# Two-layer recurrence: layer 0 cell state moved into PSUM with an SBUF copy for the next step, and layer 1's last state product issued before the input projections

A Trainium2 kernel in raw Bass, reviewed for correctness before it was run.

## The reference

~~~python
import numpy as np
import jax
import jax.numpy as jnp
def _softmax(x, axis=-1):
    return jax.nn.softmax(x, axis=axis)
def _gelu(x):
    return jax.nn.gelu(x, approximate=True)
def _silu(x):
    return jax.nn.silu(x)
def _sigmoid(x):
    return jax.nn.sigmoid(x)
def _layernorm(x, axis=-1, eps=1e-05):
    m = jnp.mean(x, axis=axis, keepdims=True)
    v = jnp.var(x, axis=axis, keepdims=True)
    return (x - m) / jnp.sqrt(v + eps)
def _scatter_add(tgt, idx, src, axis=0):
    return tgt.at[idx].add(src)
def _segment_sum(src, seg, n):
    return jax.ops.segment_sum(src, seg, n)
kernel_name = 'mk_cond_resid_d2_seqx_r8_c2f0b0'
def setup_inputs(seed: int=0):
    np.random.seed(seed)
    _w = jnp.asarray
    def _rec_inputs():
        import jax
        import jax.numpy as jnp
        _rk = jax.random.key(seed)
        x = -0.000125 + 0.9999 * jax.random.normal(jax.random.fold_in(_rk, 1), (32, 128, 128), jnp.float32)
        _lenS = 128 - jax.random.randint(jax.random.fold_in(_rk, 7), (32,), 0, max(1, 128 // 4) + 1, jnp.int32)
        _lenS2 = 128 - jax.random.randint(jax.random.fold_in(_rk, 8), (32,), 0, max(1, 128 // 4) + 1, jnp.int32)
        cond_1024 = -0.00493535 + 1.00056 * jax.random.normal(jax.random.fold_in(_rk, 11), (32, 128), jnp.float32)
        return (x, cond_1024)
    x, cond_1024 = _rec_inputs()
    def _L0_cond_setup():
        import jax, jax.numpy as jnp
        import numpy as np
        import math
        N, T, D, H = (64, 64, 128, 128)
        key = jax.random.key(seed)
        k1, k2, k3, k4 = jax.random.split(key, 4)
        x = jax.random.normal(k1, (N, T, D), dtype=jnp.float32)
        h0 = jax.random.normal(k2, (N, H), dtype=jnp.float32)
        Wx = jax.random.normal(k3, (D, 4 * H), dtype=jnp.float32) / math.sqrt(D)
        Wh = jax.random.normal(k4, (H, 4 * H), dtype=jnp.float32) / math.sqrt(H)
        b = jnp.zeros((4 * H,), dtype=jnp.float32)
        return {'x': x, 'h0': h0, 'Wx': Wx, 'Wh': Wh, 'b': b}
    _L0_cond_all = _L0_cond_setup()
    _L0_cond_in = {k: v for k, v in _L0_cond_all.items() if k in ('Wx', 'Wh', 'b')}
    del _L0_cond_all
    def _L1_cond_setup():
        import jax, jax.numpy as jnp
        from jax import lax
        import numpy as np
        B, T, U = (64, 64, 128)
        key = jax.random.key(seed)
        k1, k2, k3 = jax.random.split(key, 3)
        x = jax.random.normal(k1, (B, T, U), dtype=jnp.float32)
        h0 = jax.random.normal(k2, (B, U), dtype=jnp.float32)
        limit = float(np.sqrt(6.0 / (2 * U + 2 * U)))
        weight = jax.random.uniform(k3, (2 * U, 2 * U), minval=-limit, maxval=limit, dtype=jnp.float32)
        bias = jnp.zeros((2 * U,), dtype=jnp.float32)
        return {'x': x, 'h0': h0, 'weight': weight, 'bias': bias}
    _L1_cond_all = _L1_cond_setup()
    _L1_cond_in = {k: v for k, v in _L1_cond_all.items() if k in ('weight', 'bias')}
    del _L1_cond_all
    return {'x': x, 'cond_1024': cond_1024, 'L0_cond_Wx': _L0_cond_in['Wx'], 'L0_cond_Wh': _L0_cond_in['Wh'], 'L0_cond_b': _L0_cond_in['b'], 'L1_cond_weight': _L1_cond_in['weight'], 'L1_cond_bias': _L1_cond_in['bias']}
def reference(x, cond_1024, L0_cond_Wx, L0_cond_Wh, L0_cond_b, L1_cond_weight, L1_cond_bias):
    import jax
    import jax.numpy as jnp
    def _L0_cond_ref(x, h0, Wx, Wh, b):
        import jax, jax.numpy as jnp
        import numpy as np
        import math
        N, T, D, H = (64, 64, 128, 128)
        Hdim = h0.shape[1]
        xW = jnp.einsum('ntd,dg->ntg', x, Wx) + b
        def step(carry, xw_t):
            prev_h, prev_c = carry
            a = xw_t + prev_h @ Wh
            i = jax.nn.sigmoid(a[:, :Hdim])
            f = jax.nn.sigmoid(a[:, Hdim:2 * Hdim])
            o = jax.nn.sigmoid(a[:, 2 * Hdim:3 * Hdim])
            g = jnp.tanh(a[:, 3 * Hdim:])
            next_c = f * prev_c + i * g
            next_h = o * jnp.tanh(next_c)
            return ((next_h, next_c), next_h)
        c0 = jnp.zeros_like(h0)
        _, hs = jax.lax.scan(step, (h0, c0), jnp.swapaxes(xW, 0, 1))
        return jnp.swapaxes(hs, 0, 1)
    def _L1_cond_ref(x, h0, weight, bias):
        import jax, jax.numpy as jnp
        from jax import lax
        import numpy as np
        B, T, U = (64, 64, 128)
        units = h0.shape[-1]
        def step(h, xt):
            cell_inputs = jnp.concatenate([xt, h], axis=-1)
            m = cell_inputs @ weight + bias
            g_act = m[:, :units]
            c_act = m[:, units:]
            c = jnp.tanh(c_act)
            g = jax.nn.sigmoid(g_act + 1.0)
            h_new = g * h + (1.0 - g) * c
            return (h_new, h_new)
        xs = jnp.swapaxes(x, 0, 1)
        _, ys = lax.scan(step, h0, xs)
        return jnp.swapaxes(ys, 0, 1)
    x = x + _L0_cond_ref(x, cond_1024, L0_cond_Wx, L0_cond_Wh, L0_cond_b)
    x = x + _L1_cond_ref(x, cond_1024, L1_cond_weight, L1_cond_bias)
    return x
_drawn_inputs = setup_inputs
def setup_inputs(seed=0):
    import zlib
    import numpy as np
    out = dict(_drawn_inputs(seed))
    spreads = {'L0_cond_b': (0.0, 0.1), 'L1_cond_bias': (0.0, 0.1)}
    factors = {}
    for name, (base, spread) in spreads.items():
        noise = np.random.default_rng([zlib.crc32(name.encode()), seed]).standard_normal(out[name].shape)
        drawn = base * np.exp(spread * noise) if base else spread * noise
        out[name] = jnp.asarray(drawn.astype(out[name].dtype))
    for name, factor in factors.items():
        out[name] = (out[name] * factor).astype(out[name].dtype)
    return out
~~~

## The kernel before

This version passed the check below.

~~~python
import concourse.bass as bass
from concourse import mybir
from contextlib import ExitStack
F32 = mybir.dt.float32
F16 = mybir.dt.float16
BF16 = mybir.dt.bfloat16
ALU = mybir.AluOpType
ACT = mybir.ActivationFunctionType
P = 128
N = 32
T = 128
GS = 8
HS = GS // 2
GROUPS = T // GS
HALVES = T // HS
BODY = 2 * GS
SLOTS = BODY // HS
RING = 8
PARTS = 4
QUADRANT = 32
ONE_ROW = 3 * QUADRANT
GATE_I, GATE_F, GATE_O, GATE_G = range(4)
NG = 4
LIFT = 2048.0
def two_layer_recurrence(nc, xt, h_first, wx, wh, b, w1, out_t):
    xt_g = xt.rearrange("d (g c) -> g d c", g=GROUPS)
    xt_h = xt.rearrange("d (g c) -> g d c", g=HALVES)
    out_h = out_t.rearrange("d (g c) -> g d c", g=HALVES)
    ctx = ExitStack()
    with ctx:
        def sb(name, shape, dt=F32):
            return ctx.enter_context(nc.sbuf_tensor(name, shape, dt))
        def bank(name):
            return ctx.enter_context(nc.psum_tensor(name, [P, 512], F32))
        def sem(name):
            return ctx.enter_context(nc.semaphore(name))
        wx_s = sb("wx_s", [P, NG * P])
        wh_raw = sb("wh_raw", [P, NG * P])
        wh_rest = sb("wh_rest", [P, NG * P])
        wh_part = sb("wh_part", [P, 3, NG * P], BF16)
        w1_raw = sb("w1_raw", [P, 2, 2 * P])
        w1x_gate = sb("w1x_gate", [P, P])
        w1x_rest = sb("w1x_rest", [P, 2 * P])
        w1x_part = sb("w1x_part", [P, 3, 2 * P], BF16)
        w1h_rest = sb("w1h_rest", [P, 2 * P])
        w1h_part = sb("w1h_part", [P, 3, 2 * P], BF16)
        bias_rows = sb("bias_rows", [NG + 2, P])
        bias_rest = sb("bias_rest", [NG + 2, P])
        bias_lhs = sb("bias_lhs", [P, P], BF16)
        pick_sum = sb("pick_sum", [P, NG + 2])
        pick = sb("pick", [P, NG + 2], BF16)
        ident = sb("ident", [P, P])
        blank = sb("blank", [P, SLOTS])
        xT = sb("xT", [P, 2, GS * N])
        condT = sb("condT", [P, N])
        hT = sb("hT", [P, RING, N])
        h_high = sb("h_high", [P, PARTS, N], F16)
        h_low = sb("h_low", [P, PARTS, N], F16)
        scan_mul = sb("scan_mul", [P, N, 2])
        scan_add = sb("scan_add", [P, N, 2])
        cell = sb("cell", [P, N, 2])
        out_gate = sb("out_gate", [P, N])
        acts1 = sb("acts1", [P, 4, RING, N])
        pair1 = sb("pair1", [P, 2, N])
        u_rest = sb("u_rest", [P, 2, N])
        u_low = sb("u_low", [P, 2, N], BF16)
        x_add = sb("x_add", [P, SLOTS, HS * N])
        x1T = sb("x1T", [P, RING, N])
        outT = sb("outT", [P, SLOTS, HS * N])
        fo = [bank(f"fo_{i}") for i in range(2)]
        ig = [bank(f"ig_{i}") for i in range(2)]
        late_bank = bank("late_bank")
        forget, tanh_c = late_bank[:, 0:N], late_bank[:, N:2 * N]
        a1 = [bank(f"a1_{i}") for i in range(2)]
        x_in = [sem(f"x_in{i}") for i in range(2)]
        x_add_in = [sem(f"x_add_in{i}") for i in range(SLOTS)]
        cond_in, wx_in, wh_in, w1_in, b_in = sem("cond_in"), sem("wx_in"), sem("wh_in"), sem("w1_in"), sem("b_in")
        out_free = [sem(f"out_free{i}") for i in range(SLOTS)]
        ident_zero, ident_ready = sem("ident_zero"), sem("ident_ready")
        pick_step, pick_ready, bias_ready = sem("pick_step"), sem("pick_ready"), sem("bias_ready")
        blank_ready, cell_zero = sem("blank_ready"), sem("cell_zero")
        wh_split, w1_high, w1_split = sem("wh_split"), sem("w1_high"), sem("w1_split")
        x_projected = sem("x_projected")
        f_summed, g_summed, o_summed = sem("f_summed"), sem("g_summed"), sem("o_summed")
        f_ready, tanh_c_ready, cell_ready = sem("f_ready"), sem("tanh_c_ready"), sem("cell_ready")
        scan_in_ready = sem("scan_in_ready")
        high_ready, h_ready, low_ready = sem("high_ready"), sem("h_ready"), sem("low_ready")
        a1_summed, acts1_ready = sem("a1_summed"), sem("acts1_ready")
        pair1_ready = sem("pair1_ready")
        u_ready, u_rest_ready, u_low_ready = sem("u_ready"), sem("u_rest_ready"), sem("u_low_ready")
        x1_ready, out_ready = sem("x1_ready"), sem("out_ready")
        block = ctx.enter_context(nc.Block())
        def upper(ap):
            return ap.bitcast(BF16).rearrange("p (n two) -> p n two", two=2)[:, :, 1]
        def u_of(j):
            return acts1[:, 2, j % RING, :]
        def gate_bank(q, c):
            both = fo if q in (GATE_F, GATE_O) else ig
            first = q in (GATE_F, GATE_I)
            return both[c][:, 0:GS * N] if first else both[c][:, GS * N:2 * GS * N]
        def gate_step(q, j):
            k = j % GS
            return gate_bank(q, j // GS % 2)[:, k * N:(k + 1) * N]
        def a1_step(j):
            o = (j % GS) * 2 * N
            return a1[j // GS % 2][:, o:o + 2 * N]
        def schedule(eng, body):
            body(0, True, False)
            with eng.Fori(BODY, T - BODY, BODY) as s0:
                body(s0, False, False)
            body(T - BODY, False, True)
        @block.gpsimd
        def _(pool):
            nc.gpsimd.memset(ident[:, :], 0.0).then_inc(ident_zero, 1)
            pool.wait_ge(ident_zero, 1)
            nc.gpsimd.affine_select(out=ident[:, :], in_=ident[:, :], compare_op=ALU.not_equal, fill=1.0,
                                    base=0, pattern=[[-1, P]], channel_multiplier=1).then_inc(ident_ready, 1)
            pool.wait_ge(cond_in, 16)
            nc.gpsimd.tensor_scalar(u_of(RING - 1), condT[:, :], 2.0, None, ALU.mult).then_inc(u_ready, 1)
            pool.wait_ge(u_ready, 1)
            nc.gpsimd.tensor_tensor(u_rest[:, 1, :], u_of(RING - 1), upper(u_of(RING - 1)),
                                    ALU.subtract).then_inc(u_rest_ready, 1)
            pool.wait_ge(u_rest_ready, 1)
            nc.gpsimd.tensor_tensor(u_low[:, 1, :], u_rest[:, 1, :], upper(u_rest[:, 1, :]),
                                    ALU.subtract).then_inc(u_low_ready, 1)
            pool.wait_ge(w1_high, 1)
            nc.gpsimd.tensor_tensor(w1x_rest[:, :], w1x_rest[:, :], w1x_part[:, 0, :],
                                    ALU.subtract).then_inc(w1_split, 1)
            pool.wait_ge(w1_split, 1)
            nc.gpsimd.tensor_copy(w1x_part[:, 1, :], w1x_rest[:, :]).then_inc(w1_split, 1)
            pool.wait_ge(w1_split, 2)
            nc.gpsimd.tensor_tensor(w1x_part[:, 2, :], w1x_rest[:, :], w1x_part[:, 1, :],
                                    ALU.subtract).then_inc(w1_split, 1)
            pool.wait_ge(w1_high, 2)
            nc.gpsimd.tensor_tensor(w1h_rest[:, :], w1h_rest[:, :], w1h_part[:, 0, :],
                                    ALU.subtract).then_inc(w1_split, 1)
            pool.wait_ge(w1_split, 4)
            nc.gpsimd.tensor_copy(w1h_part[:, 1, :], w1h_rest[:, :]).then_inc(w1_split, 1)
            pool.wait_ge(w1_split, 5)
            nc.gpsimd.tensor_tensor(w1h_part[:, 2, :], w1h_rest[:, :], w1h_part[:, 1, :],
                                    ALU.subtract).then_inc(w1_split, 1)
        @block.sync
        def _(sp):
            def load_x(g, slot):
                sp.dma_start(xT[:, slot, :], xt_g[g]).then_inc(x_in[slot], 16)
            def load_add(h, slot):
                sp.dma_start(x_add[:, slot, :], xt_h[h]).then_inc(x_add_in[slot], 16)
            def store(h, slot):
                sp.wait_ge(out_ready, h + 1)
                sp.dma_start(out_h[h], outT[:, slot, :]).then_inc(out_free[slot], 16)
            load_x(0, 0)
            sp.dma_start(wx_s[:, :], wx).then_inc(wx_in, 16)
            sp.dma_start(w1_raw[:, :, :], w1.rearrange("(h k) n -> k h n", h=2)).then_inc(w1_in, 16)
            load_x(1, 1)
            for slot in range(SLOTS):
                load_add(slot, slot)
            sp.wait_ge(x_projected, 1)
            load_x(2, 0)
            def groups(g0, last):
                for c in range(2):
                    g = g0 + c
                    for half in range(2):
                        h, slot = 2 * g + half, 2 * c + half
                        if not last:
                            sp.wait_ge(x1_ready, h + 1)
                            load_add(h + SLOTS, slot)
                        if half == 0 and not (last or (last is None and c == 1)):
                            sp.wait_ge(x_projected, g + 2)
                            load_x(g + 3, 1 - c)
                        store(h, slot)
            groups(0, False)
            with sp.Fori(1, GROUPS // 2 - 2) as b0:
                groups(b0 * 2, False)
            groups(GROUPS - 4, None)
            groups(GROUPS - 2, True)
            for slot in range(SLOTS):
                sp.wait_ge(out_free[slot], 16 * (1 + HALVES // SLOTS))
        @block.tensor
        def _(pe):
            def project0(q, c, start):
                nc.tensor.matmul(gate_bank(q, c), wx_s[:, q * P:(q + 1) * P], xT[:, c, :],
                                 start=start, stop=False, skip_group_check=True)
            def project1(q, c):
                weights = w1x_gate[:, :] if q == 0 else w1_raw[:, 0, P:2 * P]
                return nc.tensor.matmul(a1[c][:, :].rearrange("p (t g n) -> p t g n", t=GS, g=2)[:, :, q, :],
                                        weights, xT[:, c, :].rearrange("p (t n) -> p t n", t=GS),
                                        start=q == 0, stop=False, skip_group_check=True)
            def bias0(qs, c):
                both, step = (fo, GATE_O - GATE_F) if qs == (GATE_F, GATE_O) else (ig, GATE_G - GATE_I)
                to = both[c][:, :].rearrange("p (q n) -> p q n", q=2)
                row = pick[:, qs[0]:qs[1] + 1:step].unsqueeze(2).to_broadcast([P, 2, GS * N])
                nc.tensor.matmul(to, bias_lhs[:, :], row, start=False, stop=False, skip_group_check=True)
            def bias1(c):
                nc.tensor.matmul(a1[c][:, :].rearrange("p (t g n) -> p t g n", t=GS, g=2), bias_lhs[:, :],
                                 pick[:, NG:NG + 2].unsqueeze(1).unsqueeze(3).to_broadcast([P, GS, 2, N]),
                                 start=False, stop=False, skip_group_check=True)
            def first_state(q, done=None):
                mm = nc.tensor.matmul(gate_step(q, 0), wh_raw[:, q * P:(q + 1) * P], condT[:, :],
                                      start=False, stop=True, skip_group_check=True)
                if done is not None:
                    mm.then_inc(done, 1)
            def high(q, j):
                for w in range(3):
                    nc.tensor.matmul(gate_step(q, j), wh_part[:, w, q * P:(q + 1) * P], h_high[:, (j - 1) % PARTS, :],
                                     start=False, stop=False, skip_group_check=True)
            def low(q, j, done=None):
                for w in range(2):
                    mm = nc.tensor.matmul(gate_step(q, j), wh_part[:, w, q * P:(q + 1) * P],
                                          h_low[:, (j - 1) % PARTS, :], start=False, stop=w == 1,
                                          skip_group_check=True)
                if done is not None:
                    mm.then_inc(done, 1)
            def layer1_input(j):
                for q in range(2):
                    to = a1_step(j)[:, q * N:(q + 1) * N]
                    for w in range(3):
                        nc.tensor.matmul(to, w1x_part[:, w, q * P:(q + 1) * P], h_high[:, j % PARTS, :],
                                         start=False, stop=False, skip_group_check=True)
                    for w in range(2):
                        nc.tensor.matmul(to, w1x_part[:, w, q * P:(q + 1) * P], h_low[:, j % PARTS, :],
                                         start=False, stop=False, skip_group_check=True)
            def layer1_state(j, parts, moving):
                for q in range(2):
                    for w in range(parts):
                        mm = nc.tensor.matmul(a1_step(j)[:, q * N:(q + 1) * N], w1h_part[:, w, q * P:(q + 1) * P],
                                              moving, start=False, stop=parts == 1, skip_group_check=True)
                return mm
            def layer1_high(r, j):
                pe.wait_ge(u_ready, r + 1)
                layer1_state(j, 3, upper(u_of(j - 1)))
            def layer1_rest(r, j):
                pe.wait_ge(u_rest_ready, r + 1)
                layer1_state(j, 2, upper(u_rest[:, (j - 1) % 2, :]))
            def layer1_low(r, j):
                pe.wait_ge(u_low_ready, r + 1)
                layer1_state(j, 1, u_low[:, (j - 1) % 2, :]).then_inc(a1_summed, 1)
            pe.wait_ge(x_in[0], 16)
            pe.wait_ge(wx_in, 16)
            for q in (GATE_F, GATE_I, GATE_G, GATE_O):
                project0(q, 0, q in (GATE_F, GATE_I))
            pe.wait_ge(pick_ready, 1)
            pe.wait_ge(bias_ready, 1)
            for qs in ((GATE_F, GATE_O), (GATE_I, GATE_G)):
                bias0(qs, 0)
            pe.wait_ge(wh_in, 16)
            pe.wait_ge(cond_in, 16)
            def body(s0, first, last):
                for j in range(BODY):
                    s, m, k = s0 + j, j // GS, j % GS
                    other = (m + 1) % 2
                    more = not (last and m == 1)
                    r, l = s - 1, (j - 1) % BODY
                    if first and j == 0:
                        first_state(GATE_F, f_summed)
                        first_state(GATE_I)
                        first_state(GATE_G, g_summed)
                        pe.wait_ge(f_ready, 1)
                        first_state(GATE_O, o_summed)
                        pe.wait_ge(w1_high, 1)
                        project1(0, 0)
                        project1(1, 0).then_inc(x_projected, 1)
                        bias1(0)
                    else:
                        if first and j == 1:
                            pe.wait_ge(wh_split, 4)
                        pe.wait_ge(high_ready, s)
                        for q in (GATE_F, GATE_I, GATE_G, GATE_O):
                            high(q, j)
                        pe.wait_ge(low_ready, s)
                        low(GATE_F, j, f_summed)
                        low(GATE_I, j)
                        low(GATE_G, j, g_summed)
                        if first and j == 1:
                            pe.wait_ge(w1_split, 6)
                        else:
                            pe.wait_ge(acts1_ready, s - 1)
                        layer1_input(l)
                        layer1_high(r, l)
                        pe.wait_ge(f_ready, s + 1)
                        low(GATE_O, j, o_summed)
                        layer1_rest(r, l)
                    if more:
                        if k == 0:
                            pe.wait_ge(x_in[other], s0 + 16 * m + 16)
                            project0(GATE_F, other, True)
                        if k == 1:
                            project0(GATE_O, other, False)
                        if k == 2:
                            project0(GATE_I, other, True)
                        if k == 3:
                            project0(GATE_G, other, False)
                        if k == 4:
                            project1(0, other)
                        if k == 5:
                            project1(1, other).then_inc(x_projected, 1)
                        if k == 6:
                            bias0((GATE_F, GATE_O), other)
                        if k == 7:
                            bias0((GATE_I, GATE_G), other)
                            bias1(other)
                    if not (first and j == 0):
                        layer1_low(r, l)
            schedule(pe, body)
            pe.wait_ge(acts1_ready, T - 1)
            pe.wait_ge(low_ready, T)
            layer1_input(BODY - 1)
            layer1_high(T - 1, BODY - 1)
            layer1_rest(T - 1, BODY - 1)
            layer1_low(T - 1, BODY - 1)
        @block.scalar
        def _(act):
            act.dma_start(bias_rows[:, :], b).then_inc(b_in, 16)
            act.dma_start(wh_raw[:, :], wh).then_inc(wh_in, 16)
            act.dma_start(condT[:, :], h_first).then_inc(cond_in, 16)
            act.wait_ge(blank_ready, SLOTS)
            nc.scalar.activation(blank[:, 0:1], blank[:, 0:1], ACT.Sigmoid)
            act.wait_ge(w1_in, 16)
            nc.scalar.activation(w1x_gate[:, :], w1_raw[:, 0, 0:P], ACT.Copy, scale=0.5)
            nc.scalar.activation(w1x_rest[:, 0:P], w1_raw[:, 0, 0:P], ACT.Copy, scale=0.5 / LIFT)
            nc.scalar.activation(w1x_rest[:, P:2 * P], w1_raw[:, 0, P:2 * P], ACT.Copy, scale=1.0 / LIFT)
            nc.scalar.activation(w1x_part[:, 0, 0:P], w1_raw[:, 0, 0:P], ACT.Copy, scale=0.5 / LIFT)
            nc.scalar.activation(w1x_part[:, 0, P:2 * P], w1_raw[:, 0, P:2 * P], ACT.Copy,
                                 scale=1.0 / LIFT).then_inc(w1_high, 1)
            nc.scalar.activation(w1h_rest[:, 0:P], w1_raw[:, 1, 0:P], ACT.Copy, scale=0.25)
            nc.scalar.activation(w1h_rest[:, P:2 * P], w1_raw[:, 1, P:2 * P], ACT.Copy, scale=0.5)
            nc.scalar.activation(w1h_part[:, 0, 0:P], w1_raw[:, 1, 0:P], ACT.Copy, scale=0.25)
            nc.scalar.activation(w1h_part[:, 0, P:2 * P], w1_raw[:, 1, P:2 * P], ACT.Copy,
                                 scale=0.5).then_inc(w1_high, 1)
            def gates(s, j):
                act.wait_ge(f_summed, s + 1)
                nc.scalar.activation(forget[:, :], gate_step(GATE_F, j), ACT.Sigmoid).then_inc(f_ready, 1)
                act.wait_ge(g_summed, s + 1)
                nc.scalar.activation(scan_mul[:, :, 1], gate_step(GATE_I, j), ACT.Sigmoid)
                nc.scalar.activation(scan_add[:, :, 0], gate_step(GATE_G, j), ACT.Tanh).then_inc(scan_in_ready, 1)
                act.wait_ge(o_summed, s + 1)
                nc.scalar.activation(out_gate[:, :], gate_step(GATE_O, j), ACT.Sigmoid)
            def state(s):
                act.wait_ge(cell_ready, s + 1)
                nc.scalar.activation(tanh_c[:, :], cell[:, :, 1], ACT.Tanh).then_inc(tanh_c_ready, 1)
            def layer1(r, j):
                i = (j - 1) % RING
                act.wait_ge(a1_summed, r + 1)
                nc.scalar.activation(acts1[:, 0:4:3, i, :], a1_step(j).rearrange("p (g n) -> p g n", g=2), ACT.Tanh)
                nc.scalar.activation(acts1[:, 1, i, :], a1_step(j)[:, 0:N], ACT.Tanh,
                                     scale=-1.0).then_inc(acts1_ready, 1)
            def body(s0, first, last):
                for j in range(BODY):
                    s = s0 + j
                    gates(s, j)
                    state(s)
                    if not (first and j == 0):
                        layer1(s - 1, (j - 1) % BODY)
            schedule(act, body)
            layer1(T - 1, BODY - 1)
        @block.vector
        def _(dve):
            steps = [0]
            def then(ins):
                steps[0] += 1
                ins.then_inc(pick_step, 1)
                dve.wait_ge(pick_step, steps[0])
            for slot in range(SLOTS):
                nc.vector.memset(blank[:, slot:slot + 1], 0.0).then_inc(blank_ready, 1)
            nc.vector.memset(scan_mul[:, :, :].rearrange("p n two -> p (n two)"), 0.0).then_inc(out_free[0], 16)
            nc.vector.memset(scan_add[:, :, :].rearrange("p n two -> p (n two)"), 0.0).then_inc(out_free[1], 16)
            nc.vector.memset(cell[:, :, :].rearrange("p n two -> p (n two)"), 0.0).then_inc(cell_zero, 1)
            nc.vector.memset(forget[:, :], 0.0).then_inc(out_free[2], 16)
            then(nc.vector.memset(bias_lhs[:, :], 0.0))
            nc.vector.memset(bias_lhs[ONE_ROW:P, :], 1.0).then_inc(out_free[3], 16)
            dve.wait_ge(ident_ready, 1)
            then(nc.vector.tensor_tensor(pick_sum[:, :], ident[:, 0:NG + 2], ident[:, QUADRANT:QUADRANT + NG + 2],
                                         ALU.add))
            then(nc.vector.tensor_tensor(pick_sum[:, :], pick_sum[:, :],
                                         ident[:, 2 * QUADRANT:2 * QUADRANT + NG + 2], ALU.add))
            then(nc.vector.tensor_tensor(pick_sum[:, NG:NG + 1], pick_sum[:, NG:NG + 1],
                                         ident[:, ONE_ROW:ONE_ROW + 1], ALU.add))
            nc.vector.tensor_copy(pick[:, 0:NG], pick_sum[:, 0:NG])
            nc.vector.tensor_scalar(pick[:, NG:NG + 1], pick_sum[:, NG:NG + 1], 0.5, None, ALU.mult)
            nc.vector.tensor_copy(pick[:, NG + 1:NG + 2], pick_sum[:, NG + 1:NG + 2]).then_inc(pick_ready, 1)
            dve.wait_ge(b_in, 16)
            then(nc.vector.tensor_tensor(bias_rest[:, :], bias_rows[:, :], upper(bias_rows[:, :]), ALU.subtract))
            nc.vector.tensor_tensor(bias_lhs[0:NG + 2, :], bias_rest[:, :], upper(bias_rest[:, :]), ALU.subtract)
            nc.vector.tensor_copy(bias_lhs[QUADRANT:QUADRANT + NG + 2, :], upper(bias_rest[:, :]))
            nc.vector.tensor_copy(bias_lhs[2 * QUADRANT:2 * QUADRANT + NG + 2, :],
                                  upper(bias_rows[:, :])).then_inc(bias_ready, 1)
            dve.wait_ge(wh_in, 16)
            nc.vector.tensor_scalar(wh_part[:, 0, :], wh_raw[:, :], 1.0 / LIFT, None, ALU.mult).then_inc(wh_split, 1)
            dve.wait_ge(wh_split, 1)
            nc.vector.scalar_tensor_tensor(out=wh_rest[:, :], in0=wh_raw[:, :], scalar=1.0 / LIFT,
                                           in1=wh_part[:, 0, :], op0=ALU.mult,
                                           op1=ALU.subtract).then_inc(wh_split, 1)
            dve.wait_ge(wh_split, 2)
            nc.vector.tensor_copy(wh_part[:, 1, :], wh_rest[:, :]).then_inc(wh_split, 1)
            dve.wait_ge(wh_split, 3)
            nc.vector.tensor_tensor(wh_part[:, 2, :], wh_rest[:, :], wh_part[:, 1, :],
                                    ALU.subtract).then_inc(wh_split, 1)
            def keep(s, first):
                if first:
                    dve.wait_ge(cell_zero, 1)
                dve.wait_ge(f_ready, s + 1)
                nc.vector.tensor_tensor(scan_add[:, :, 1], forget[:, :], cell[:, :, 1],
                                        ALU.mult).then_inc(scan_in_ready, 1)
            def cell_state(s):
                dve.wait_ge(scan_in_ready, 2 * s + 2)
                nc.vector.tensor_tensor_scan(cell[:, :, :].rearrange("p n two -> p (n two)"),
                                             scan_mul[:, :, :].rearrange("p n two -> p (n two)"),
                                             scan_add[:, :, :].rearrange("p n two -> p (n two)"),
                                             0.0, ALU.mult, ALU.add).then_inc(cell_ready, 1)
            def hidden(s, j):
                dve.wait_ge(tanh_c_ready, s + 1)
                nc.vector.scalar_tensor_tensor(out=h_high[:, j % PARTS, :], in0=out_gate[:, :], scalar=LIFT,
                                               in1=tanh_c[:, :], op0=ALU.mult, op1=ALU.mult).then_inc(high_ready, 1)
                nc.vector.tensor_tensor(hT[:, j % RING, :], out_gate[:, :], tanh_c[:, :], ALU.mult).then_inc(h_ready, 1)
                dve.wait_ge(h_ready, s + 1)
                nc.vector.scalar_tensor_tensor(out=h_low[:, j % PARTS, :], in0=hT[:, j % RING, :], scalar=LIFT,
                                               in1=h_high[:, j % PARTS, :], op0=ALU.mult,
                                               op1=ALU.subtract).then_inc(low_ready, 1)
            def layer1(r, j):
                i = (j - 1) % RING
                dve.wait_ge(acts1_ready, r + 1)
                nc.vector.scalar_tensor_tensor(out=pair1[:, :, :], in0=acts1[:, 0:2, i, :], scalar=1.0,
                                               in1=acts1[:, 2:4, i, :], op0=ALU.add,
                                               op1=ALU.mult).then_inc(pair1_ready, 1)
                dve.wait_ge(pair1_ready, r + 1)
                nc.vector.scalar_tensor_tensor(out=u_of(j), in0=pair1[:, 0, :], scalar=0.5,
                                               in1=pair1[:, 1, :], op0=ALU.mult,
                                               op1=ALU.add).then_inc(u_ready, 1)
                dve.wait_ge(u_ready, r + 2)
                nc.vector.tensor_tensor(u_rest[:, j % 2, :], u_of(j), upper(u_of(j)),
                                        ALU.subtract).then_inc(u_rest_ready, 1)
            def layer1_low(r, j):
                dve.wait_ge(u_rest_ready, r + 2)
                nc.vector.tensor_tensor(u_low[:, j % 2, :], u_rest[:, j % 2, :], upper(u_rest[:, j % 2, :]),
                                        ALU.subtract).then_inc(u_low_ready, 1)
            def add_layer0(slot, x_count):
                o = slot % 2 * HS
                dve.wait_ge(x_add_in[slot], x_count)
                nc.vector.tensor_tensor(x1T[:, o:o + HS, :].rearrange("p t n -> p (t n)"),
                                        hT[:, o:o + HS, :].rearrange("p t n -> p (t n)"),
                                        x_add[:, slot, :], ALU.add).then_inc(x1_ready, 1)
            def add_layer1(slot, free):
                o = slot % 2 * HS
                dve.wait_ge(out_free[slot], free)
                nc.vector.scalar_tensor_tensor(
                    out=outT[:, slot, :], in0=acts1[:, 2, o:o + HS, :].rearrange("p t n -> p (t n)"), scalar=0.5,
                    in1=x1T[:, o:o + HS, :].rearrange("p t n -> p (t n)"),
                    op0=ALU.mult, op1=ALU.add).then_inc(out_ready, 1)
            def until_cell(s0, j, first):
                s, half, k = s0 + j, j // HS, j % HS
                slot = (half - 1) % SLOTS
                if not (first and j < 2):
                    layer1(s - 2, (j - 2) % BODY)
                keep(s, first and j == 0)
                if not (first and j < 2):
                    layer1_low(s - 2, (j - 2) % BODY)
                cell_state(s)
                if k == 0 and not (first and half == 0):
                    add_layer0(slot, s0 + 16 if half else s0)
                if k == 2 and not (first and half == 0):
                    add_layer1(slot, s0 + 16 if half else s0)
            def body(s0, first):
                for j in range(BODY):
                    if not (first and j == 0):
                        hidden(s0 + j - 1, (j - 1) % BODY)
                    until_cell(s0, j, first)
            body(0, True)
            with dve.Fori(BODY, T - BODY, BODY) as s0:
                body(s0, False)
            body(T - BODY, False)
            hidden(T - 1, BODY - 1)
            layer1(T - 2, BODY - 2)
            layer1_low(T - 2, BODY - 2)
            add_layer0(SLOTS - 1, 16 * (HALVES // SLOTS))
            layer1(T - 1, BODY - 1)
            add_layer1(SLOTS - 1, 16 * (HALVES // SLOTS))
_INS = ["x", "cond_1024", "L0_cond_Wx", "L0_cond_Wh", "biases", "L1_cond_weight"]
def kernel(**inputs):
    import numpy as _np
    import concourse.bacc as _bacc
    from concourse import mybir as _mybir
    from concourse.bass_utils import run_bass_kernel_spmd as _run
    nc = _bacc.Bacc("TRN2", target_bir_lowering=False, num_devices=1)
    x = _np.asarray(inputs["x"])
    n, t, d = x.shape
    laid = {
        "x": x.transpose(2, 1, 0).reshape(d, t * n),
        "cond_1024": _np.asarray(inputs["cond_1024"]).T,
        "L0_cond_Wx": _np.asarray(inputs["L0_cond_Wx"]),
        "L0_cond_Wh": _np.asarray(inputs["L0_cond_Wh"]),
        "biases": _np.concatenate([_np.asarray(inputs["L0_cond_b"]).reshape(-1, d),
                                   _np.asarray(inputs["L1_cond_bias"]).reshape(-1, d)]),
        "L1_cond_weight": _np.asarray(inputs["L1_cond_weight"]),
    }
    arrays, args = {}, []
    for name in _INS:
        a = _np.ascontiguousarray(laid[name])
        arrays[f"in_{name}_dram"] = a
        args.append(nc.dram_tensor(f"in_{name}_dram", a.shape, _mybir.dt.from_np(a.dtype), kind="ExternalInput").ap())
    out = nc.dram_tensor("out_0_dram", (d, t * n), F32, kind="ExternalOutput").ap()
    two_layer_recurrence(nc, *args, out)
    r = _run(nc, [arrays], core_ids=[0])
    return _np.ascontiguousarray(r.results[0]["out_0_dram"].reshape(d, t, n).transpose(2, 1, 0))
~~~

## The change

The scan's result is placed in a PSUM bank of its own, so that ScalarE takes the tanh of the cell from its nearer memory on the step's critical path. The forget product already reads one PSUM operand, so VectorE copies the new cell into `last_cell` in SBUF while ScalarE works, and the next step multiplies from that copy. `forget` and `tanh_c` stay together in a second bank, away from the cell. On TensorE, the final low-part product of layer 1 now comes before the projection work of the step, so layer 1's activations can start sooner.

~~~diff
--- before.py
+++ after.py
@@ -57,9 +57,8 @@
         h_high = sb("h_high", [P, PARTS, N], F16)
         h_low = sb("h_low", [P, PARTS, N], F16)
         scan_mul = sb("scan_mul", [P, N, 2])
         scan_add = sb("scan_add", [P, N, 2])
-        cell = sb("cell", [P, N, 2])
         out_gate = sb("out_gate", [P, N])
         acts1 = sb("acts1", [P, 4, RING, N])
         pair1 = sb("pair1", [P, 2, N])
         u_rest = sb("u_rest", [P, 2, N])
@@ -68,10 +67,12 @@
         x1T = sb("x1T", [P, RING, N])
         outT = sb("outT", [P, SLOTS, HS * N])
         fo = [bank(f"fo_{i}") for i in range(2)]
         ig = [bank(f"ig_{i}") for i in range(2)]
-        late_bank = bank("late_bank")
-        forget, tanh_c = late_bank[:, 0:N], late_bank[:, N:2 * N]
+        cell_bank, act_bank = bank("cell_bank"), bank("act_bank")
+        cell = cell_bank[:, 0:2 * N].rearrange("p (n two) -> p n two", two=2)
+        last_cell = sb("last_cell", [P, N])
+        forget, tanh_c = act_bank[:, 0:N], act_bank[:, N:2 * N]
         a1 = [bank(f"a1_{i}") for i in range(2)]
         x_in = [sem(f"x_in{i}") for i in range(2)]
         x_add_in = [sem(f"x_add_in{i}") for i in range(SLOTS)]
         cond_in, wx_in, wh_in, w1_in, b_in = sem("cond_in"), sem("wx_in"), sem("wh_in"), sem("w1_in"), sem("b_in")
@@ -82,8 +83,9 @@
         wh_split, w1_high, w1_split = sem("wh_split"), sem("w1_high"), sem("w1_split")
         x_projected = sem("x_projected")
         f_summed, g_summed, o_summed = sem("f_summed"), sem("g_summed"), sem("o_summed")
         f_ready, tanh_c_ready, cell_ready = sem("f_ready"), sem("tanh_c_ready"), sem("cell_ready")
+        cell_copied = sem("cell_copied")
         scan_in_ready = sem("scan_in_ready")
         high_ready, h_ready, low_ready = sem("high_ready"), sem("h_ready"), sem("low_ready")
         a1_summed, acts1_ready = sem("a1_summed"), sem("acts1_ready")
         pair1_ready = sem("pair1_ready")
@@ -278,8 +280,9 @@
                         layer1_high(r, l)
                         pe.wait_ge(f_ready, s + 1)
                         low(GATE_O, j, o_summed)
                         layer1_rest(r, l)
+                        layer1_low(r, l)
                     if more:
                         if k == 0:
                             pe.wait_ge(x_in[other], s0 + 16 * m + 16)
                             project0(GATE_F, other, True)
@@ -297,10 +300,8 @@
                             bias0((GATE_F, GATE_O), other)
                         if k == 7:
                             bias0((GATE_I, GATE_G), other)
                             bias1(other)
-                    if not (first and j == 0):
-                        layer1_low(r, l)
             schedule(pe, body)
             pe.wait_ge(acts1_ready, T - 1)
             pe.wait_ge(low_ready, T)
             layer1_input(BODY - 1)
@@ -362,9 +363,9 @@
             for slot in range(SLOTS):
                 nc.vector.memset(blank[:, slot:slot + 1], 0.0).then_inc(blank_ready, 1)
             nc.vector.memset(scan_mul[:, :, :].rearrange("p n two -> p (n two)"), 0.0).then_inc(out_free[0], 16)
             nc.vector.memset(scan_add[:, :, :].rearrange("p n two -> p (n two)"), 0.0).then_inc(out_free[1], 16)
-            nc.vector.memset(cell[:, :, :].rearrange("p n two -> p (n two)"), 0.0).then_inc(cell_zero, 1)
+            nc.vector.memset(last_cell[:, :], 0.0).then_inc(cell_zero, 1)
             nc.vector.memset(forget[:, :], 0.0).then_inc(out_free[2], 16)
             then(nc.vector.memset(bias_lhs[:, :], 0.0))
             nc.vector.memset(bias_lhs[ONE_ROW:P, :], 1.0).then_inc(out_free[3], 16)
             dve.wait_ge(ident_ready, 1)
@@ -397,16 +398,19 @@
             def keep(s, first):
                 if first:
                     dve.wait_ge(cell_zero, 1)
                 dve.wait_ge(f_ready, s + 1)
-                nc.vector.tensor_tensor(scan_add[:, :, 1], forget[:, :], cell[:, :, 1],
+                nc.vector.tensor_tensor(scan_add[:, :, 1], forget[:, :], last_cell[:, :],
                                         ALU.mult).then_inc(scan_in_ready, 1)
             def cell_state(s):
                 dve.wait_ge(scan_in_ready, 2 * s + 2)
                 nc.vector.tensor_tensor_scan(cell[:, :, :].rearrange("p n two -> p (n two)"),
                                              scan_mul[:, :, :].rearrange("p n two -> p (n two)"),
                                              scan_add[:, :, :].rearrange("p n two -> p (n two)"),
                                              0.0, ALU.mult, ALU.add).then_inc(cell_ready, 1)
+            def copy_cell(s):
+                dve.wait_ge(cell_ready, s + 1)
+                nc.vector.tensor_copy(last_cell[:, :], cell[:, :, 1]).then_inc(cell_copied, 1)
             def hidden(s, j):
                 dve.wait_ge(tanh_c_ready, s + 1)
                 nc.vector.scalar_tensor_tensor(out=h_high[:, j % PARTS, :], in0=out_gate[:, :], scalar=LIFT,
                                                in1=tanh_c[:, :], op0=ALU.mult, op1=ALU.mult).then_inc(high_ready, 1)
@@ -457,8 +461,9 @@
                 if k == 0 and not (first and half == 0):
                     add_layer0(slot, s0 + 16 if half else s0)
                 if k == 2 and not (first and half == 0):
                     add_layer1(slot, s0 + 16 if half else s0)
+                copy_cell(s)
             def body(s0, first):
                 for j in range(BODY):
                     if not (first and j == 0):
                         hidden(s0 + j - 1, (j - 1) % BODY)
~~~

## The check

The check is the build for the chip, then a run in the instruction-level simulator with its race detector on. The run must end, and the outputs must be finite and agree with the reference within bounds. The ways it can end:

A. it passes
B. a data race: two accesses to the same memory (SBUF, PSUM or DRAM) that nothing orders, a PSUM bank conflict among them
C. a semaphore race: a wait that different increments can meet, or an increment or clear that is not ordered with a wait and can change what the wait sees
D. deadlock or hang: instructions wait on each other for ever, whether the build finds the cycle, the simulator stops, or the run times out
E. NaN or inf turns up in an output or on the way
F. wrong values: finite, but they differ from the reference by more than the check allows
G. a read of memory that was never written or still holds another tile's data, or an access out of bounds
H. the build refuses the kernel: no space, an operand or instruction that the hardware rules do not allow, or a check of the builder such as low-precision accumulation
I. the chip stops the program with an error

## The review, before the run

**PSUM budget and shapes.** `fo` 2, `ig` 2, `cell_bank`, `act_bank` and `a1` 2 make exactly eight banks. `cell` is a 64-column fp32 view. The scan writes all 64 columns before anything reads them, so the dropped memset of `cell` leaves no unwritten read. `keep` takes `forget` from PSUM and `last_cell` from SBUF, so it has only one PSUM tensor input. All outputs into PSUM are fp32.

**last_cell.** The memset increments `cell_zero` once and `keep(0)` waits for 1. Nothing waits on `cell_copied`, so the order has to come from elsewhere.
- Read after write: `copy_cell(s-1)` is followed by `hidden(s-1)`, which waits on `h_ready` from a later VectorE instruction before `keep(s)` runs. The passing version already relies on this in-order completion: `h_low` reads `h_high` after waiting only on `h_ready`.
- Write after read: `keep(s)` increments `scan_in_ready`, and `cell_state(s)` waits for `2 * s + 2` before `copy_cell(s)`. Safe.

**cell, write against read.** `copy_cell(s)` waits `cell_ready >= s + 1`. The next scan is after `hidden(s)`, whose `tanh_c_ready` wait covers ScalarE's read and whose `h_ready` wait covers the copy. Safe.

**act_bank.** ScalarE writes `forget(s+1)` after `f_summed`. TensorE raises that after `low_ready`, so both VectorE reads of `tanh_c(s)` are over. ScalarE writes `tanh_c(s)` after `cell_ready`, so `keep(s)` has finished with `forget`. Safe.

**cell_bank, read against read.** This is the weak place. ScalarE's `state(s)` waits `act.wait_ge(cell_ready, s + 1)` and reads `cell[:, :, 1]`. VectorE's `copy_cell(s)` waits `dve.wait_ge(cell_ready, s + 1)` and reads the same columns of the same bank on all 128 partitions.

One increment releases both, and neither waits for the other. On the 12 of 16 steps per body with no `add_layer0` or `add_layer1` between scan and copy, the two start almost together. The first is step 0.

The bytes do not conflict, since both only read. The bank does: the Trainium skill's "PSUM — Partial Sum Buffer" page counts simultaneous reads by ScalarE and VectorE in one bank and quadrant as a collision, with wrong data likely. Giving the cell its own bank separates the copy from the write of `tanh_c`, but not from the tanh's read. The old version had `cell` in SBUF, and no bank there was read by both engines. A wait on `tanh_c_ready >= s + 1` before the copy would order the pair.

**layer1_low moved.** It waits `u_low_ready >= s`. VectorE supplies that in `layer1_low(s-2)` after `keep(s)`, which needs `f_ready`; TensorE has already issued the F sum. No cycle.

ScalarE may now read `a1` while projections run. `project1` and `bias1` run at k = 4, 5, 7 into `a1[other]`, while step `l` lies in the current bank. At k = 0, when `l` lies in the other bank, the only projection is `project0` into `fo[other]`. By k = 4 the `acts1_ready >= s - 1` wait has drained that bank. Safe.

**Loads and counts.** The `x_projected` increments are unchanged in number. The SP loads run far enough ahead that no new cycle forms. `cell_ready` gets one increment per step against `s + 1`.

**Numerics.** The scan still gives g, then i·g + f·c, in fp32, and the copy is exact.

**Least trust.** `copy_cell` against `state`. The doubt is whether the race detector counts two reads of one bank.

A 0.31, B 0.60, C 0.01, D 0.02, E 0.01, F 0.01, G 0.01, H 0.02, I 0.01.

Forecast: B.

## The result

The version failed with a data race.

~~~text
PsumBankConflict: PSUM bank conflict (core 0): Activation READ(cell_bank) and the earlier DVE READ(cell_bank) both use PSUM bank 4, partitions 0-31, and nothing orders them: the earlier instruction is DVE instruction #27 and engine Activation is only synchronized with DVE instructions through #26. Two engines may not access one 2048-byte PSUM bank within the same 32-partition quadrant at the same time, reads included and whether or not their bytes overlap (here partitions 0-127 on DVE and 0-127 on Activation): the bank is one single-ported RAM per partition and the hardware does not arbitrate. On trn2 the NEFF runs to completion and NRT reports TRAINIUM_NC_ERROR_TYPE_PSUM_COLLISION (NRT_EXEC_COMPLETED_WITH_ERR, code 1004), a colliding read can return corrupted data and a colliding Activation or DVE write is mostly dropped; measured for every pairing of a PE write, an Activation read or write and a DVE read or write in one block, clean across quadrants and across banks. Order the two with a semaphore wait, or put them on different banks. (neuron-cc's scheduler fences such pairs, in a pass concourse does not run; Tile serializes the accesses to each PSUM bank.)
Prior Instruction I-3356 : DVE TensorCopy wait:S[cell_ready]>=1 out=[dt.float32@last_cell_set:[[32, 128], [1, 32]]] in=[dt.float32@cell_bank_set+1:[[512, 128], [2, 32]]]  update:S[cell_copied]++1
Current Instruction I-2706 : ACT Activation wait:S[cell_ready]>=1 out=[dt.float32@act_bank_set+32:[[512, 128], [1, 32]]] in=[dt.float32@cell_bank_set+1:[[512, 128], [2, 32]], 0, 1, 0] func=ActivationFunctionType.Tanh  update:S[tanh_c_ready]++1
~~~

## The repair

A later version passed the same check. Against the failing version:

~~~diff
--- before.py
+++ after.py
@@ -58,6 +58,7 @@
         h_low = sb("h_low", [P, PARTS, N], F16)
         scan_mul = sb("scan_mul", [P, N, 2])
         scan_add = sb("scan_add", [P, N, 2])
+        forget = sb("forget", [P, N])
         out_gate = sb("out_gate", [P, N])
         acts1 = sb("acts1", [P, 4, RING, N])
         pair1 = sb("pair1", [P, 2, N])
@@ -68,10 +69,9 @@
         outT = sb("outT", [P, SLOTS, HS * N])
         fo = [bank(f"fo_{i}") for i in range(2)]
         ig = [bank(f"ig_{i}") for i in range(2)]
-        cell_bank, act_bank = bank("cell_bank"), bank("act_bank")
+        cell_bank, tanh_bank = bank("cell_bank"), bank("tanh_bank")
         cell = cell_bank[:, 0:2 * N].rearrange("p (n two) -> p n two", two=2)
-        last_cell = sb("last_cell", [P, N])
-        forget, tanh_c = act_bank[:, 0:N], act_bank[:, N:2 * N]
+        tanh_c = tanh_bank[:, 0:N]
         a1 = [bank(f"a1_{i}") for i in range(2)]
         x_in = [sem(f"x_in{i}") for i in range(2)]
         x_add_in = [sem(f"x_add_in{i}") for i in range(SLOTS)]
@@ -84,7 +84,6 @@
         x_projected = sem("x_projected")
         f_summed, g_summed, o_summed = sem("f_summed"), sem("g_summed"), sem("o_summed")
         f_ready, tanh_c_ready, cell_ready = sem("f_ready"), sem("tanh_c_ready"), sem("cell_ready")
-        cell_copied = sem("cell_copied")
         scan_in_ready = sem("scan_in_ready")
         high_ready, h_ready, low_ready = sem("high_ready"), sem("h_ready"), sem("low_ready")
         a1_summed, acts1_ready = sem("a1_summed"), sem("acts1_ready")
@@ -364,7 +363,7 @@
                 nc.vector.memset(blank[:, slot:slot + 1], 0.0).then_inc(blank_ready, 1)
             nc.vector.memset(scan_mul[:, :, :].rearrange("p n two -> p (n two)"), 0.0).then_inc(out_free[0], 16)
             nc.vector.memset(scan_add[:, :, :].rearrange("p n two -> p (n two)"), 0.0).then_inc(out_free[1], 16)
-            nc.vector.memset(last_cell[:, :], 0.0).then_inc(cell_zero, 1)
+            nc.vector.memset(cell[:, :, :].rearrange("p n two -> p (n two)"), 0.0).then_inc(cell_zero, 1)
             nc.vector.memset(forget[:, :], 0.0).then_inc(out_free[2], 16)
             then(nc.vector.memset(bias_lhs[:, :], 0.0))
             nc.vector.memset(bias_lhs[ONE_ROW:P, :], 1.0).then_inc(out_free[3], 16)
@@ -399,7 +398,7 @@
                 if first:
                     dve.wait_ge(cell_zero, 1)
                 dve.wait_ge(f_ready, s + 1)
-                nc.vector.tensor_tensor(scan_add[:, :, 1], forget[:, :], last_cell[:, :],
+                nc.vector.tensor_tensor(scan_add[:, :, 1], forget[:, :], cell[:, :, 1],
                                         ALU.mult).then_inc(scan_in_ready, 1)
             def cell_state(s):
                 dve.wait_ge(scan_in_ready, 2 * s + 2)
@@ -407,9 +406,6 @@
                                              scan_mul[:, :, :].rearrange("p n two -> p (n two)"),
                                              scan_add[:, :, :].rearrange("p n two -> p (n two)"),
                                              0.0, ALU.mult, ALU.add).then_inc(cell_ready, 1)
-            def copy_cell(s):
-                dve.wait_ge(cell_ready, s + 1)
-                nc.vector.tensor_copy(last_cell[:, :], cell[:, :, 1]).then_inc(cell_copied, 1)
             def hidden(s, j):
                 dve.wait_ge(tanh_c_ready, s + 1)
                 nc.vector.scalar_tensor_tensor(out=h_high[:, j % PARTS, :], in0=out_gate[:, :], scalar=LIFT,
@@ -462,7 +458,6 @@
                     add_layer0(slot, s0 + 16 if half else s0)
                 if k == 2 and not (first and half == 0):
                     add_layer1(slot, s0 + 16 if half else s0)
-                copy_cell(s)
             def body(s0, first):
                 for j in range(BODY):
                     if not (first and j == 0):
~~~

## Which parts matter

Each of these was run through the same check:

- only the part of the repair at lines 61 to 61 (from `out_gate = sb("out_gate", [P, N])`) of the failing version: failed with a data race, as before
- only the part of the repair at lines 367 to 367 (from `nc.vector.memset(last_cell[:, :], 0.0).then_inc(cell_zero, 1)`) of the failing version: read memory that it had not written, or went out of bounds ("RuntimeError: Attempt to read data for sbuf tensor last_cell (id: 38) accessed memory that's uninitialized")
- only the part of the repair at lines 402 to 402 (from `nc.vector.tensor_tensor(scan_add[:, :, 1], forget[:, :], last_cell[:, `) of the failing version: was refused by the build ("AssertionError: tensor_tensor: in0 and in1 cannot both be in PSUM; an instruction reads at most one non-scalar input from PSUM (copy one to SBUF first) /   line 471, in _: body(0, True) /   line 470, in body: until_cell(s0, j, first)")
- only the part of the repair at lines 410 to 465 (from `def copy_cell(s):`) of the failing version: gave wrong values ("output 0 (32, 128, 128): relative error 1.116e-01 (under 2e-2 is asked for); farthest at (6, 43, 121): 0.25590500235557556 for 1.2397487163543701")
- the repair without its part at lines 71 to 74 (from `cell_bank, act_bank = bank("cell_bank"), bank("act_bank")`) of the failing version: was refused by the build ("AssertionError: tensor_tensor: in0 and in1 cannot both be in PSUM; an instruction reads at most one non-scalar input from PSUM (copy one to SBUF first) /   line 467, in _: body(0, True) /   line 466, in body: until_cell(s0, j, first)")
- the repair without its part at lines 87 to 87 (from `cell_copied = sem("cell_copied")`) of the failing version: passed the check

## Why

**The fault.** The change puts the cell state in PSUM with `cell = cell_bank[:, 0:2 * N].rearrange("p (n two) -> p n two", two=2)`, and two engines then read it after the same event. On ScalarE, `state(s)` waits `act.wait_ge(cell_ready, s + 1)` and takes the tanh of `cell[:, :, 1]`. On VectorE, `copy_cell(s)` waits `dve.wait_ge(cell_ready, s + 1)` and runs `nc.vector.tensor_copy(last_cell[:, :], cell[:, :, 1])`. The scan's one increment releases both, and neither waits for the other.

The message fits this exactly. Both instructions carry `wait:S[cell_ready]>=1`, so this is step 0. VectorE's instructions up to there, in code order, are:
- 10 memsets: four of `blank`, then `scan_mul`, `scan_add`, `last_cell`, `forget` and two of `bias_lhs`;
- 6 for `pick_sum` and `pick`;
- 4 for the bias parts;
- 4 for `wh_part` and `wh_rest`.

That is 24. `keep(0)` is #25, the scan #26 and the copy #27. ScalarE's wait reaches the scan, "only synchronized with DVE instructions through #26", and the conflicting read is #27. Bank 4 is `cell_bank`, since the two `fo` and two `ig` banks come before it. No byte is in dispute. The unit that must be ordered is the bank in each quadrant, reads included.

**What the repair does.** It deletes `copy_cell` and its call, so VectorE no longer reads the bank beside the tanh. The forget product reads `cell[:, :, 1]` straight from PSUM. That read is ordered: `hidden(s)` waits `dve.wait_ge(tanh_c_ready, s + 1)` before `keep(s + 1)` is reached, so ScalarE has finished with the cell. The next tanh waits for the next scan's `cell_ready`, and the scan follows that `keep`. The conflict is cured, not hidden.

The other lines support the deletion:
- An instruction may take one tensor input from PSUM, so `forget` must move to SBUF. Changing only the `keep` line, or keeping the old bank lines, was refused with "in0 and in1 cannot both be in PSUM".
- `keep(0)` now reads `cell`, so `cell` gets the zero memset. That memset alone left `last_cell` unwritten and failed on that read.
- Deleting the copy alone gave wrong values and no bank conflict in the result shown. `last_cell` then holds its zeros for ever and the forget term is lost. This also ties the conflict to the copy.
- `forget = sb("forget", [P, N])` alone failed as before, because the later line binds `forget` to `act_bank` again.

Removing `cell_copied` does not matter; the repair without that part passed. The earlier issue of `layer1_low` on TensorE stays in the repaired version, which passes, so it has no share in the fault. The renaming of `act_bank` has no role of its own.

**Not settled.** Making `copy_cell` wait for `tanh_c_ready >= s + 1` should also order the pair, at the price of a copy before `hidden` on the critical path (not run). No run compares the speed of the versions.

## On a chip

Yes, it can do harm whenever the two reads overlap. The Trainium skill's page "PSUM — Partial Sum Buffer" reports a ScalarE read against a VectorE read in one bank and quadrant as a measured collision: the run completes with status 1004 and colliding reads can return wrong data. How often these short 32-column reads would meet on a chip is not run.

## The review in hindsight

The forecast was right, and the deciding step was "One increment releases both, and neither waits for the other", joined to the rule that reads of one bank collide without sharing bytes. It also named the first trip correctly, "The first is step 0". The open question it left, "whether the race detector counts two reads of one bank", is answered by the message: "reads included and whether or not their bytes overlap".

One number is wrong. "On the 12 of 16 steps per body with no `add_layer0` or `add_layer1`" should be 8 of 16: `HS` is 4, and `k == 0` and `k == 2` each add an instruction in every half, so 8 steps have one. In the first body, where half 0 is skipped, 10 steps have none. The count did not bear on the outcome, because an add between scan and copy only delays the copy and orders nothing against ScalarE.

## What to carry to other kernels

When a buffer moves from SBUF to PSUM, list every engine that touches its bank again, and require an order between each pair, reads against reads included. Two consumers that wait on the same producer semaphore are not ordered with each other by that wait. Giving a buffer its own bank keeps other buffers away but does nothing for two engines that both read that buffer. Also check each VectorE instruction for a second PSUM tensor input, since at most one of its tensor inputs may come from PSUM.
